# A change to a kernel

A Trainium2 kernel in raw Bass for eight cores. Each change is traced through the code before it is run; then its result is given, and at the end why.

## The inputs

From the reference program:

~~~python
kernel_name = 'mk_prb_d1_jaxref_1024_7b8ebb'
def setup_inputs(seed: int = 0):
    np.random.seed(seed)
    _w = jnp.asarray
    def _L0_attn_setup():
        import jax, jax.numpy as jnp
        import numpy as np
        key = jax.random.key(seed)
        k1, k2, k3 = jax.random.split(key, 3)
        N, S, D = (8, 2048, 1024)
        x = jax.random.normal(k1, (N, S, D), dtype=jnp.float32)
        std = np.sqrt(2.0 / D).astype(np.float32)
        w_lhs = jax.random.normal(k2, (1, 1, D), dtype=jnp.float32) * std
        w_rhs = jax.random.normal(k3, (1, 1, D), dtype=jnp.float32) * std
        return {'x': x, 'w_lhs': w_lhs, 'w_rhs': w_rhs}
    _L0_attn_in = _L0_attn_setup()
    def _L0_ffn_setup():
        import jax, jax.numpy as jnp
        import numpy as np
        TOP_K = 2
        key = jax.random.key(seed)
        k1, k2, k3, k4, k5 = jax.random.split(key, 5)
        B, S, D, F, E = (2, 1024, 1024, 2048, 8)
        return {'x': jax.random.normal(k1, (B, S, D), dtype=jnp.float32), 'router_kernel_DE': jax.random.normal(k2, (D, E), dtype=jnp.float32) * 0.02, 'kernel_gating_EDF': jax.random.normal(k3, (E, D, F), dtype=jnp.float32) * 0.02, 'kernel_up_EDF': jax.random.normal(k4, (E, D, F), dtype=jnp.float32) * 0.02, 'kernel_down_EFD': jax.random.normal(k5, (E, F, D), dtype=jnp.float32) * 0.02}
    _L0_ffn_in = _L0_ffn_setup()
    _d = {
        "L0_attn_x": _L0_attn_in["x"],
        "L0_attn_w_lhs": _L0_attn_in["w_lhs"],
        "L0_attn_w_rhs": _L0_attn_in["w_rhs"],
        "L0_ffn_router_kernel_DE": _L0_ffn_in["router_kernel_DE"],
        "L0_ffn_kernel_gating_EDF": _L0_ffn_in["kernel_gating_EDF"],
        "L0_ffn_kernel_up_EDF": _L0_ffn_in["kernel_up_EDF"],
        "L0_ffn_kernel_down_EFD": _L0_ffn_in["kernel_down_EFD"],
    }
    _x0 = _d["L0_attn_x"]
    _d["L0_attn_x"] = jax.random.normal(jax.random.fold_in(jax.random.key(seed), 1), (16, 2048, 1024), dtype=_x0.dtype)
    del _x0
    return _d
~~~

## The kernel

This version passes the check below. Parts that the changes do not touch are left out, as marked.

~~~python
import numpy as np
import ml_dtypes
import concourse.bass as bass
import concourse.mybir as mybir
from concourse.bass_utils import run_bass_kernel_spmd
from contextlib import ExitStack
F32 = mybir.dt.float32
BF16 = mybir.dt.bfloat16
I32 = mybir.dt.int32
U32 = mybir.dt.uint32
AF = mybir.ActivationFunctionType
ALU = mybir.AluOpType
AX = mybir.AxisListType
B, S, D, FF, NE = 16, 2048, 1024, 2048, 8
NCORES = 8
NSEQ = B // NCORES
TOKENS = NSEQ * S
NT = TOKENS // 128
LNT = S // 128
NDC = D // 128
NFC = FF // 128
EPS = 1e-5
NP0 = LNT // 2
RSQRT_BITS = float(0x5f3759df)
BLK = 256
NB = (2 * TOKENS - NE) // BLK + NE
NSL = NB * BLK // 128
NGU = 8
NGD = 4
PADROWS = 256
SKIP = 65536.0
class Count:
    def __init__(self):
        self.n = 0
    def up(self, by=1):
        self.n += by
        return by
def build_nc():
    nc = bass.Bass("TRN2", target_bir_lowering=False)
    x_h = nc.dram_tensor("x", [TOKENS, D], F32, kind="ExternalInput").ap()
    wl_h = nc.dram_tensor("wl", [128, NDC], F32, kind="ExternalInput").ap()
    wr_h = nc.dram_tensor("wr", [128, NDC], F32, kind="ExternalInput").ap()
    rt_h = nc.dram_tensor("rt", [128, NDC * NE], F32, kind="ExternalInput").ap()
    wgu_h = nc.dram_tensor("wgu", [NE * NGU * 128, 4096], F32, kind="ExternalInput").ap()
    wd_h = nc.dram_tensor("wd", [NE * NGD * 128, 4096], F32, kind="ExternalInput").ap()
    cb_h = nc.dram_tensor("cb", [128, 384], BF16, kind="ExternalInput").ap()
    cf_h = nc.dram_tensor("cf", [128, 384], F32, kind="ExternalInput").ap()
    tab0_h = nc.dram_tensor("tab0", [128, 2 * NSL], F32, kind="ExternalInput").ap()
    out_h = nc.dram_tensor("out", [TOKENS + PADROWS, D], F32, kind="ExternalOutput").ap()
    tabd = nc.dram_tensor("tabd", [128 * NSL, 2], F32, kind="Internal").ap()
    xnd = nc.dram_tensor("xnd", [TOKENS, D], BF16, kind="Internal").ap()
    with ExitStack() as ctx:
        E = ctx.enter_context
        base = nc.sbuf_base
        at = {"off": (base + 31) // 32 * 32}
        def place(name, cols, dt, offset=None):
            size = cols * (2 if dt == BF16 else 4)
            if offset is None:
                offset = at["off"]
                at["off"] = offset + (size + 31) // 32 * 32
            return nc.alloc_sbuf_tensor_at(name, [128, cols], dt, offset=offset)
        a0 = at["off"]
        wgu = place("wgu_sb", NGU * 4096, BF16)
# ... lines 64 to 69 left out
        y_sb = [place(f"y_sb{i}", 2 * D, F32, b0 + 8192 + 8192 * i) for i in range(2)]
# ... lines 71 to 73 left out
        c0 = at["off"]
        wd = place("wd_sb", NGD * 4096, BF16)
        x_sb = [place(f"x_sb{i}", D, F32, c0 + 4096 * i) for i in range(4)]
        r_at = c0 + 16384
        logits = place("logits", NT * NE, F32, r_at)
        za = place("za", NT * NE, F32, r_at + 1024)
        zb = place("zb", NT * NE, F32, r_at + 2048)
        zc = place("zc", NT * NE, F32, r_at + 3072)
# ... lines 82 to 86 left out
        posi = place("posi", 2 * NT, I32, r_at + 8704)
        small = place("small", 640, F32, r_at + 9216)
        ejt = place("ejt", NB * (NE - 1), F32, r_at + 13440)
        rsrc = place("rsrc", 4 * NT, F32, r_at + 11776)
        tabs = place("tabs", 2 * NSL, F32, r_at + 12288)
        xg = [place(f"xg{i}", 2 * D, BF16) for i in range(2)]
        xt = [place(f"xt{i}", NDC * BLK, BF16) for i in range(2)]
        attn = place("attn", S, BF16)
# ... lines 95 to 101 left out
        cb = place("cb_sb", 384, BF16)
        cf = place("cf_sb", 384, F32)
        wl_sb = place("wl_sb", NDC, F32)
        wr_sb = place("wr_sb", NDC, F32)
        wlr = place("wlr", NDC, F32)
        rt_bf = place("rt_bf", NDC * NE, BF16)
        pidx = place("pidx", 2 * NT, U32)
        gidx = place("gidx", NSL, U32)
        sidx = place("sidx", NSL, U32)
        wrow = place("wrow", NSL, F32)
        igu = place("igu", NB * NGU, U32)
        idn = place("idn", NB * NGD, U32)
        assert at["off"] <= nc.sbuf_usable_end, at["off"]
        ident, ustrict, ones = cb[:, 0:128], cb[:, 128:256], cb[:, 256:384]
        tokid, kk, ecol = cf[:, 0:NT], cf[:, 128:144], cf[:, 144:152]
        epsc = cf[:, 300:301]
        jrow = cf[:, 160:160 + NB]
        gu_off = cf[:, 256:256 + NGU]
        d_off = cf[:, 264:264 + NGD]
        PS = [E(nc.psum_tensor(f"PS{i}", [128, 512], F32)) for i in range(8)]
        SB, AB, TF = PS[0:4], PS[4:6], PS[6:8]
        TB = [t[:].bitcast(BF16) for t in TF]
        GB = PS[0:3]
        DB = [PS[4], PS[5], PS[3], PS[7]]
        def sem(name):
            return E(nc.semaphore(name))
        d_const = sem("d_const")
        d_rt = sem("d_rt")
        d_x0 = [sem(f"d_x0_{i}") for i in range(NP0)]
        d_tab = sem("d_tab")
        d_tabs = sem("d_tabs")
        d_x = [sem(f"d_x{i}") for i in range(4)]
        d_xn = sem("d_xn")
        d_xr = [sem(f"d_xr{i}") for i in range(2)]
# ... lines 136 to 141 left out
        d_y = sem("d_y")
        v_c = sem("v_c")
# ... lines 144 to 148 left out
        v_at = sem("v_at")
        v_av = sem("v_av")
        v_z = sem("v_z")
        v_dd = sem("v_dd")
        v_m = sem("v_m")
        v_cum = sem("v_cum")
        v_pos = sem("v_pos")
        v_idx = sem("v_idx")
        v_h = sem("v_h")
        v_xt = sem("v_xt")
# ... lines 159 to 167 left out
        a_y = sem("a_y")
        t_tr = sem("t_tr")
        t_lg = sem("t_lg")
        t_s = sem("t_s")
        t_at = sem("t_at")
        t_av = sem("t_av")
        t_cum = sem("t_cum")
# ... lines 175 to 177 left out
        NQ = NT
        N_CONST = 4
        Q_LOG = (3, 7, 11, 15)
        Q_CUM = 19
        Q_IDX = 30
        def x_ready(n):
            m = n - LNT
            return d_x[m % 4], 16 * (m // 4 + 1)
        def fm_ready(n):
            if n < LNT:
                return (v_fm, n // 2 + 1) if n % 2 == 0 else (a_fm, n // 2 + 1)
            return a_fm, NP0 + n - LNT + 1
        def ln_pair(q):
            return q < 2 * NP0 and q % 2 == 0
        def fm3(s):
            return xn_fm[s][:].rearrange("p (dc t) -> p dc t", dc=NDC)
        def a3(t):
            return t[:].rearrange("p (t e) -> p t e", e=NE)
        def over_e(ap):
            return ap.unsqueeze(2).broadcast_to([128, NT, NE])
        def over_t(ap):
            return ap.unsqueeze(1).broadcast_to([128, NT, NE])
        def sync_prog(sp):
            def load_pair(i):
                sp.dma_start(out=x0_sb[i][:].rearrange("p (t d) -> p t d", t=2),
                             in_=x_h[i * 256:(i + 1) * 256, :].rearrange("(t p) d -> p t d", p=128)).then_inc(d_x0[i], 16)
            def load_x(n):
                s, _ = x_ready(n)
                sp.dma_start(out=x_sb[n % 4][:], in_=x_h[n * 128:(n + 1) * 128, :]).then_inc(s, 16)
            load_pair(0)
            sp.dma_start(out=cf[:], in_=cf_h).then_inc(d_const, 16)
# ... lines 209 to 215 left out
            def ln_tile(n):
                sp.wait_ge(a_xn, n + 1)
                s, tc = n // LNT, n % LNT
                sp.dma_start(out=xnd[n * 128:(n + 1) * 128, :], in_=xn_tm[s][:, tc * D:(tc + 1) * D]).then_inc(d_xn, 16)
                if LNT <= n < NT - 4:
                    load_x(n + 4)
            def load_res(q):
                if q >= 2:
                    sp.wait_ge(d_out[q % 2], 16 * (q // 2))
                sp.dma_start(out=xr[q % 2][:], in_=x_h[q * 128:(q + 1) * 128, :]).then_inc(d_xr[q % 2], 16)
            for n in range(LNT):
                ln_tile(n)
            load_res(0)
            load_res(1)
            for q in range(NQ):
# ... lines 231 to 233 left out
                if q >= 1:
                    sp.wait_ge(v_av, q)
                    sp.dma_start(out=out_h[(q - 1) * 128:q * 128, :], in_=xr[(q - 1) % 2][:]).then_inc(d_out[(q - 1) % 2], 16)
                    if q + 1 < NQ:
                        load_res(q + 1)
            sp.wait_ge(v_av, NQ)
            sp.dma_start(out=out_h[(NQ - 1) * 128:NQ * 128, :], in_=xr[(NQ - 1) % 2][:]).then_inc(d_out[(NQ - 1) % 2], 16)
            for i in range(2):
                sp.wait_ge(d_out[i], 16 * (NQ // 2))
            sp.wait_ge(d_y, 64 * NB)
        def gpsimd_prog(pool):
            last_tok = pool.to_reg(TOKENS - 1)
            last_gu = pool.to_reg(NE * NGU * 128 - 1)
            last_d = pool.to_reg(NE * NGD * 128 - 1)
            pool.dma_start(out=rt_bf[:], in_=rt_h).then_inc(d_rt, 16)
            pool.dma_start(out=tabd.rearrange("(p s) k -> p (s k)", p=128), in_=tab0_h).then_inc(d_tab, 16)
            pool.wait_ge(t_av, LNT)
            for g in range(NGU):
                pool.dma_start(out=wgu[:, g * 4096:(g + 1) * 4096], in_=wgu_h[g * 128:(g + 1) * 128, :]).then_inc(d_gu0, 16)
            pool.wait_ge(v_pos, 1)
            pool.wait_ge(d_tab, 16)
            for col in range(2 * NT):
                pool.indirect_dma_start(
                    out=tabd[:, :], out_offset=bass.IndirectOffsetOnAxis(ap=pidx[:, col:col + 1], axis=0),
                    in_=rsrc[:, 2 * col:2 * col + 2], in_offset=None).then_inc(d_tab, 16)
            pool.wait_ge(d_tab, 16 * (2 * NT + 1))
            pool.dma_start(out=tabs[:], in_=tabd.rearrange("(p s) k -> p (s k)", p=128)).then_inc(d_tabs, 16)
            def gather(j):
                for i in range(2):
                    c = 2 * j + i
                    pool.indirect_dma_start(
                        out=xg[j % 2][:, i * D:(i + 1) * D], out_offset=None, in_=xnd[:, :],
                        in_offset=bass.IndirectOffsetOnAxis(ap=gidx[:, c:c + 1], axis=0),
                        bounds_check=last_tok, oob_is_err=False).then_inc(d_xg[j % 2], 16)
            def add_rows(j, part):
                i, half = part // 2, part % 2
                if part == 0:
                    pool.wait_ge(a_y, 4 * (j + 1))
                    if j > 0:
                        pool.wait_ge(d_y, 64 * j)
                    else:
                        pool.wait_ge(d_out[0], 16 * (NQ // 2))
                        pool.wait_ge(d_out[1], 16 * (NQ // 2))
                c = 2 * j + i
                pool.indirect_dma_start(
                    out=out_h[:, :], out_offset=bass.IndirectOffsetOnAxis(ap=sidx[:, c:c + 1], axis=0),
                    in_=y_sb[j % 2][:, i * D + half * 512:i * D + (half + 1) * 512], in_offset=None,
                    element_offset=half * 512, compute_op=ALU.add).then_inc(d_y, 16)
            pool.wait_ge(v_idx, 1)
            pool.wait_ge(d_xn, 16 * NT)
            gather(0)
            gather(1)
            for g in range(NGD):
                pool.dma_start(out=wd[:, g * 4096:(g + 1) * 4096], in_=wd_h[g * 128:(g + 1) * 128, :]).then_inc(d_wd0, 16)
            for j in range(NB):
                if j + 2 < NB:
                    pool.wait_ge(t_xt, 2 * (j + 1))
                    gather(j + 2)
                if j > 0:
                    add_rows(j - 1, 0)
                    if j + 1 == NB:
                        for part in range(1, 4):
                            add_rows(j - 1, part)
                if j + 1 < NB:
                    for g in range(NGU):
                        pool.wait_ge(t_gu, j * NFC + 2 * g + 2)
                        c = (j + 1) * NGU + g
                        pool.indirect_dma_start(
                            out=wgu[:, g * 4096:(g + 1) * 4096], out_offset=None, in_=wgu_h[:, :],
                            in_offset=bass.IndirectOffsetOnAxis(ap=igu[:, c:c + 1], axis=0),
                            bounds_check=last_gu, oob_is_err=False).then_inc(d_gu[g], 16)
                        if j > 0 and g in (1, 3, 5):
                            add_rows(j - 1, g // 2 + 1)
                    for g in range(NGD):
                        pool.wait_ge(t_d, j * NFC + 4 * g + 4)
                        c = (j + 1) * NGD + g
                        pool.indirect_dma_start(
                            out=wd[:, g * 4096:(g + 1) * 4096], out_offset=None, in_=wd_h[:, :],
                            in_offset=bass.IndirectOffsetOnAxis(ap=idn[:, c:c + 1], axis=0),
                            bounds_check=last_d, oob_is_err=False).then_inc(d_wd[g], 16)
            for part in range(4):
                add_rows(NB - 1, part)
        def vector_prog(v):
            c = Count()
            v.wait_ge(d_const, 16 * N_CONST)
            v.tensor_tensor(wlr[:], wl_sb[:], wr_sb[:], op=ALU.mult).then_inc(v_wlr, 1)
            def stats0(i):
                v.wait_ge(d_x0[i], 16)
                for k in range(4):
                    v.bn_stats(st0[:, 24 * i + 6 * k:24 * i + 6 * k + 6],
                               x0_sb[i][:, k * 512:(k + 1) * 512]).then_inc(v_c, c.up())
                v.wait_ge(v_c, c.n)
                for k in range(2):
                    n = 2 * i + k
                    ins = v.bn_aggr(st0[:, 192 + 2 * n:194 + 2 * n], st0[:, 12 * n:12 * n + 12])
                ins.then_inc(v_var, 1)
            def rstd0(i):
                v.wait_ge(a_sq, i + 1)
# ... lines 332 to 335 left out
                v.scalar_tensor_tensor(st0[:, 240 + 2 * i:242 + 2 * i], mean, -1.0, rstd,
                                       op0=ALU.mult, op1=ALU.mult).then_inc(v_st, 1)
            def fm0(n):
                v.wait_ge(t_tr, n + 1)
                v.tensor_copy(fm3(0)[:, :, n * 128:(n + 1) * 128],
                              TB[n % 2].rearrange("p (dc t) -> p dc t", dc=NDC)).then_inc(v_fm, 1)
# ... lines 342 to 375 left out
            def row_max(q):
                for kt in range(4):
                    v.wait_ge(t_s, 4 * q + kt + 1)
                    v.reduce_max(astat[:, kt:kt + 1], SB[kt][:], axis=AX.X).then_inc(v_c, c.up())
                v.wait_ge(v_c, c.n)
                o = 8 + q % 2
                v.reduce_max(astat[:, o:o + 1], astat[:, 0:4], axis=AX.X, negate=True).then_inc(v_mx, 1)
            def add_attn(q):
                o = 12 + 4 * (q % 2)
                v.wait_ge(a_exp, q + 1)
                v.reduce_sum(astat[:, 20:21], astat[:, o:o + 4], axis=AX.X).then_inc(v_c, c.up())
                v.wait_ge(v_c, c.n)
                v.reciprocal(astat[:, 21:22], astat[:, 20:21]).then_inc(v_c, c.up())
                v.wait_ge(d_xr[q % 2], 16 * (q // 2 + 1))
                v.wait_ge(t_av, q + 1)
                v.wait_ge(v_c, c.n)
                for dh in range(2):
                    part = xr[q % 2][:, dh * 512:(dh + 1) * 512]
                    i = v.scalar_tensor_tensor(part, AB[dh][:], astat[:, 21:22], part, op0=ALU.mult, op1=ALU.add)
                i.then_inc(v_av, 1)
            def copy_attn_t(q):
                for half in range(2):
                    v.wait_ge(t_at, 2 * q + half + 1)
                    if half == 0 and q > 0:
                        v.wait_ge(t_av, q)
                    v.tensor_copy(attn_t[:, half * 1024:(half + 1) * 1024], TB[half]).then_inc(v_at, 1)
# ... lines 402 to 409 left out
            def route_a():
                v.wait_ge(a_lg, 5)
                v.tensor_reduce(m1, a3(logits), axis=AX.X, op=ALU.max, negate=True).then_inc(v_c, c.up())
                v.wait_ge(v_c, c.n)
                v.tensor_tensor(a3(za), a3(logits), over_e(m1), op=ALU.add).then_inc(v_z, 1)
# ... lines 415 to 431 left out
            def route_c():
                v.wait_ge(v_c, c.n)
                v.scalar_tensor_tensor(zb[:], mask1[:], -2.0, za[:], op0=ALU.mult, op1=ALU.add).then_inc(v_c, c.up())
                v.wait_ge(v_c, c.n)
                v.tensor_reduce(m2, a3(zb), axis=AX.X, op=ALU.max).then_inc(v_c, c.up())
                v.wait_ge(v_c, c.n)
                v.tensor_tensor(dd, m2, m1, op=ALU.subtract).then_inc(v_dd, 1)
                v.tensor_tensor(a3(za), a3(zb), over_e(m2), op=ALU.is_ge).then_inc(v_c, c.up())
                v.wait_ge(v_c, c.n)
                v.tensor_tensor(a3(zc), a3(za), over_t(ecol), op=ALU.mult).then_inc(v_c, c.up())
                v.wait_ge(v_c, c.n)
                v.tensor_reduce(cm, a3(zc), axis=AX.X, op=ALU.max).then_inc(v_c, c.up())
                v.wait_ge(v_c, c.n)
                v.tensor_tensor(a3(mask2), a3(zc), over_e(cm), op=ALU.is_ge).then_inc(v_c, c.up())
                v.wait_ge(v_c, c.n)
                v.tensor_tensor(msum[:], mask1[:], mask2[:], op=ALU.add).then_inc(v_m, 1)
            def take_counts():
                v.wait_ge(t_cum, 1)
                v.tensor_copy(cum[:], TF[0][:, 0:NT * NE])
                v.tensor_copy(tot[:], TF[1][:, 0:NT * NE]).then_inc(v_cum, 1)
            def route_d():
                v.wait_ge(a_ed, 1)
                v.tensor_scalar(cm, se, 1.0, None, op0=ALU.add).then_inc(v_c, c.up())
                v.wait_ge(v_c, c.n)
                v.reciprocal(w1, cm).then_inc(v_c, c.up())
                v.wait_ge(v_c, c.n)
                v.tensor_tensor(w2, se, w1, op=ALU.mult).then_inc(v_c, c.up())
                v.wait_ge(v_c, c.n)
                r4 = rsrc[:].rearrange("p (w n k) -> p w n k", w=2, k=2)
                for which, w in enumerate((w1, w2)):
                    v.tensor_copy(r4[:, which, :, 0], tokid)
                    v.tensor_copy(r4[:, which, :, 1], w).then_inc(v_c, c.up())
                v.wait_ge(v_cum, 1)
                src, dst = tot, za
                for k in (1, 2, 4, 8, 16):
                    v.wait_ge(v_c, c.n)
                    v.tensor_copy(dst[:, 0:k * NE], src[:, 0:k * NE])
                    v.tensor_tensor(dst[:, k * NE:], src[:, k * NE:], src[:, 0:(NT - k) * NE], op=ALU.add).then_inc(v_c, c.up())
                    src, dst = dst, (zb if dst is za else za)
                v.wait_ge(v_c, c.n)
                v.tensor_copy(cnt, za[:, (NT - 1) * NE:]).then_inc(v_c, c.up())
                v.wait_ge(v_c, c.n)
                v.tensor_tensor(zc[:], za[:], tot[:], op=ALU.subtract).then_inc(v_c, c.up())
                v.wait_ge(v_c, c.n)
                v.tensor_tensor(cum[:], cum[:], zc[:], op=ALU.add).then_inc(v_c, c.up())
            def route_e():
                v.wait_ge(v_c, c.n)
                over = za[:, 0:128].rearrange("p (e k) -> p e k", k=16)
                v.tensor_tensor(over, cnt.unsqueeze(2).broadcast_to([128, NE, 16]),
                                kk.unsqueeze(1).broadcast_to([128, NE, 16]), op=ALU.is_gt).then_inc(v_c, c.up())
                v.wait_ge(v_c, c.n)
                v.tensor_reduce(nb, over, axis=AX.X, op=ALU.add).then_inc(v_c, c.up())
                src, dst = nb, be
                for k in (1, 2, 4):
                    v.wait_ge(v_c, c.n)
                    v.tensor_copy(dst[:, 0:k], src[:, 0:k])
                    v.tensor_tensor(dst[:, k:], src[:, k:], src[:, 0:NE - k], op=ALU.add).then_inc(v_c, c.up())
                    src, dst = dst, (tb if dst is be else be)
                v.wait_ge(v_c, c.n)
                v.tensor_tensor(rs, be, nb, op=ALU.subtract).then_inc(v_c, c.up())
                v.wait_ge(v_c, c.n)
                v.tensor_scalar(rs, rs, float(BLK), None, op0=ALU.mult).then_inc(v_c, c.up())
                v.wait_ge(v_c, c.n)
                v.tensor_tensor(a3(cum), a3(cum), over_t(rs), op=ALU.add).then_inc(v_c, c.up())
                v.wait_ge(v_c, c.n)
                v.tensor_tensor(zb[:], cum[:], mask1[:], op=ALU.mult)
                v.tensor_tensor(zc[:], cum[:], mask2[:], op=ALU.mult).then_inc(v_c, c.up())
                v.wait_ge(v_c, c.n)
                v.tensor_reduce(lo[:, 0:NT], a3(zb), axis=AX.X, op=ALU.add)
                v.tensor_reduce(lo[:, NT:], a3(zc), axis=AX.X, op=ALU.add).then_inc(v_c, c.up())
                v.wait_ge(v_c, c.n)
                v.tensor_copy(posi[:], lo).then_inc(v_c, c.up())
                v.wait_ge(v_c, c.n)
                v.tensor_scalar(za[:, 0:2 * NT].bitcast(I32), posi[:], 127, None, op0=ALU.bitwise_and)
                v.tensor_scalar(za[:, 2 * NT:4 * NT].bitcast(I32), posi[:], 7, None, op0=ALU.logical_shift_right).then_inc(v_c, c.up())
                v.wait_ge(v_c, c.n)
                v.tensor_copy(lo, za[:, 0:2 * NT].bitcast(I32))
                v.tensor_copy(hi, za[:, 2 * NT:4 * NT].bitcast(I32)).then_inc(v_c, c.up())
                v.wait_ge(v_c, c.n)
                v.scalar_tensor_tensor(pidx[:], lo, float(NSL), hi, op0=ALU.mult, op1=ALU.add).then_inc(v_pos, 1)
            def route_f():
                v.wait_ge(v_c, c.n)
                e3 = ejt[:].rearrange("p (j e) -> p j e", e=NE - 1)
                v.tensor_tensor(e3, be[:, 0:NE - 1].unsqueeze(1).broadcast_to([128, NB, NE - 1]),
                                jrow.unsqueeze(2).broadcast_to([128, NB, NE - 1]), op=ALU.is_le).then_inc(v_c, c.up())
                ej, same = zb[:, 0:NB], zb[:, 64:64 + NB]
                v.wait_ge(v_c, c.n)
                v.tensor_reduce(ej, e3, axis=AX.X, op=ALU.add).then_inc(v_c, c.up())
                v.wait_ge(v_c, c.n)
                v.tensor_tensor(same[:, 1:NB], ej[:, 1:NB], ej[:, 0:NB - 1], op=ALU.is_equal).then_inc(v_c, c.up())
                v.wait_ge(v_c, c.n)
                v.memset(same[:, 0:1], 0.0)
                v.tensor_scalar(zc[:, 0:NB], ej, float(128 * NGU), None, op0=ALU.mult)
                v.tensor_scalar(zc[:, 64:64 + NB], ej, float(128 * NGD), None, op0=ALU.mult).then_inc(v_c, c.up())
                v.wait_ge(v_c, c.n)
                v.scalar_tensor_tensor(za[:, 0:NB], same, SKIP, zc[:, 0:NB], op0=ALU.mult, op1=ALU.add)
                v.scalar_tensor_tensor(za[:, 64:64 + NB], same, SKIP, zc[:, 64:64 + NB], op0=ALU.mult, op1=ALU.add).then_inc(v_c, c.up())
                v.wait_ge(v_c, c.n)
                v.tensor_tensor(igu[:].rearrange("p (j g) -> p j g", g=NGU),
                                za[:, 0:NB].unsqueeze(2).broadcast_to([128, NB, NGU]),
                                gu_off.unsqueeze(1).broadcast_to([128, NB, NGU]), op=ALU.add)
                v.tensor_tensor(idn[:].rearrange("p (j g) -> p j g", g=NGD),
                                za[:, 64:64 + NB].unsqueeze(2).broadcast_to([128, NB, NGD]),
                                d_off.unsqueeze(1).broadcast_to([128, NB, NGD]), op=ALU.add).then_inc(v_c, c.up())
            def tables():
                v.wait_ge(d_tabs, 16)
                t3 = tabs[:].rearrange("p (s k) -> p s k", k=2)
                v.tensor_copy(sidx[:], t3[:, :, 0])
                v.tensor_scalar(gidx[:], t3[:, :, 0], float(TOKENS - 1), None, op0=ALU.min)
                v.tensor_copy(wrow[:], t3[:, :, 1]).then_inc(v_idx, 1)
            stats0(0)
            for i in range(NP0):
                if i + 1 < NP0:
# ... lines 545 to 550 left out
            for q in range(NQ):
# ... lines 552 to 563 left out
                    route_d()
                if q == 21:
                    route_e()
                if q == 22:
                    route_f()
                if q == Q_IDX:
                    tables()
                if q + 1 < NQ:
                    row_max(q + 1)
                if q == Q_CUM:
                    take_counts()
            add_attn(NQ - 1)
            def rows_t(j, i):
                v.wait_ge(t_xt, 2 * j + i + 1)
                v.tensor_copy(xt[j % 2][:].rearrange("p (dc t) -> p dc t", dc=NDC)[:, :, i * 128:(i + 1) * 128],
                              TB[0].rearrange("p (dc t) -> p dc t", dc=NDC)).then_inc(v_xt, 1)
            rows_t(0, 0)
            rows_t(0, 1)
            for j in range(NB):
                for fc in range(NFC):
                    k = j * NFC + fc
                    v.wait_ge(a_si, k + 1)
                    v.tensor_tensor(h_sb[:, fc * BLK:(fc + 1) * BLK], sg_sb[k % 3][:], GB[k % 3][:, BLK:2 * BLK],
                                    op=ALU.mult).then_inc(v_h, 1)
                    if j + 1 < NB and fc == 8:
                        rows_t(j + 1, 0)
                if j + 1 < NB:
                    rows_t(j + 1, 1)
        def scalar_prog(s):
            def sqrt0(i):
                s.wait_ge(v_var, i + 1)
                var = st0[:, 192 + 4 * i:196 + 4 * i].rearrange("p (i k) -> p i k", k=2)[:, :, 1]
                s.activation(st0[:, 224 + 2 * i:226 + 2 * i], var, AF.Sqrt, bias=epsc).then_inc(a_sq, 1)
            def norm0(n):
                s.wait_ge(v_st, n // 2 + 1)
                s.activation(xn_tm0[:, n * D:(n + 1) * D], x0_sb[n // 2][:, n % 2 * D:(n % 2 + 1) * D], AF.Identity,
                             bias=st0[:, 240 + n:241 + n], scale=st0[:, 224 + n:225 + n]).then_inc(a_xn, 1)
            def ln_norm(n):
                o = 32 * (n // 2 % 2)
                tc = n % LNT
                s.wait_ge(v_st, n // 2 + 1)
                s.activation(xn_tm1[:, tc * D:(tc + 1) * D], x_sb[n % 4][:], AF.Identity,
                             bias=lstat[:, o + 30 + n % 2:o + 31 + n % 2],
                             scale=lstat[:, o + 28 + n % 2:o + 29 + n % 2]).then_inc(a_xn, 1)
            def ln_fm(n):
                sq, tc = n // LNT, n % LNT
                s.wait_ge(t_tr, n + 1)
                s.copy(fm3(sq)[:, :, tc * 128:(tc + 1) * 128],
                       TB[n % 2].rearrange("p (dc t) -> p dc t", dc=NDC)).then_inc(a_fm, 1)
# ... lines 613 to 650 left out
            for q in range(NQ):
# ... lines 652 to 661 left out
                if q in Q_LOG:
                    k = Q_LOG.index(q)
                    s.wait_ge(t_lg, k + 2)
                    s.copy(logits[:, (LNT + 4 * k) * NE:(LNT + 4 * k + 4) * NE], TF[0][:, 0:4 * NE]).then_inc(a_lg, 1)
                if q == 16:
                    s.wait_ge(v_z, 1)
                    s.activation(zb[:], za[:], AF.Exp).then_inc(a_ez, 1)
                if q == 18:
                    s.wait_ge(v_dd, 1)
                    s.activation(small[:, 192:224], small[:, 96:128], AF.Exp).then_inc(a_ed, 1)
            for j in range(NB):
# ... lines 673 to 679 left out
                    s.activation(sg_sb[k % 3][:], GB[k % 3][:, 0:BLK], AF.Silu).then_inc(a_si, 1)
                s.wait_ge(t_d, (j + 1) * NFC)
                if j >= 2:
                    s.wait_ge(d_y, 64 * (j - 1))
                for i in range(2):
                    for half in range(2):
                        s.activation(y_sb[j % 2][:, i * D + half * 512:i * D + (half + 1) * 512], DB[2 * i + half][:],
                                     AF.Copy, scale=wrow[:, 2 * j + i:2 * j + i + 1]).then_inc(a_y, 1)
        def tensor_prog(t):
            def ln_tr(n):
                sq, tc = n // LNT, n % LNT
                t.wait_ge(a_xn, n + 1)
                for dc in range(NDC):
                    i = t.transpose(TB[n % 2][:, dc * 128:(dc + 1) * 128],
                                    xn_tm[sq][:, tc * D + dc * 128:tc * D + (dc + 1) * 128], ident)
                i.then_inc(t_tr, 1)
# ... lines 696 to 717 left out
            def rows_t(j, i):
                if i == 0:
                    t.wait_ge(d_xg[j % 2], 32 * (j // 2 + 1))
                if 2 * j + i > 0:
                    t.wait_ge(v_xt, 2 * j + i)
                for dc in range(NDC):
                    ins = t.transpose(TB[0][:, dc * 128:(dc + 1) * 128],
                                      xg[j % 2][:, i * D + dc * 128:i * D + (dc + 1) * 128], ident)
                ins.then_inc(t_xt, 1)
# ... lines 727 to 745 left out
            for q in range(NQ):
                t.wait_ge(a_exp, q + 1)
                if q > 0:
                    t.wait_ge(v_at, 2 * q)
                elif q == 0:
                    t.wait_ge(v_fm, NP0)
# ... lines 752 to 755 left out
                    t.wait_ge(a_lg, Q_LOG.index(q - 1) + 2)
                if q == Q_CUM + 1:
                    t.wait_ge(v_cum, 1)
                for half in range(2):
                    for k in range(8):
                        kc = half * 8 + k
                        i = t.transpose(TB[half][:, k * 128:(k + 1) * 128], attn[:, kc * 128:(kc + 1) * 128], ident)
# ... lines 763 to 765 left out
                if ln_pair(q):
                    for n in (LNT + q, LNT + q + 1):
                        t.wait_ge(v_at, 2 * q + n % 2 + 1)
                        ln_tr(n)
                if q in Q_LOG:
                    t.wait_ge(v_at, 2 * q + 1)
                    for k in range(4):
                        i = log_tile(LNT + 4 * Q_LOG.index(q) + k, TF[0][:, k * NE:(k + 1) * NE])
                    i.then_inc(t_lg, 1)
                if q == Q_CUM:
                    t.wait_ge(v_at, 2 * q + 2)
                    t.wait_ge(v_m, 1)
                    t.matmul(TF[0][:, 0:NT * NE], ustrict, msum[:], start=True, stop=True)
                    t.matmul(TF[1][:, 0:NT * NE], ones, msum[:], start=True, stop=True).then_inc(t_cum, 1)
                if q > 0:
                    t.wait_ge(v_av, q)
                elif q == 0:
                    t.wait_ge(a_lg, 1)
                sq = q // LNT
                for kc in range(16):
                    if kc % 8 == 0:
                        t.wait_ge(v_at, 2 * q + kc // 8 + 1)
                    for dh in range(2):
                        i = t.matmul(AB[dh][:], attn_t[:, kc * 128:(kc + 1) * 128],
# ... lines 790 to 840 left out
_NC_CACHE = {}
def _get_nc():
    if 0 not in _NC_CACHE:
        _NC_CACHE[0] = build_nc()
    return _NC_CACHE[0]
def constants():
    p = np.arange(128)
    cb = np.zeros((128, 384), dtype=ml_dtypes.bfloat16)
    cb[:, 0:128] = np.eye(128)
    cb[:, 128:256] = p[:, None] < p[None, :]
    cb[:, 256:384] = 1.0
    cf = np.zeros((128, 384), dtype=np.float32)
    cf[:, 0:NT] = 128 * np.arange(NT)[None, :] + p[:, None]
    cf[:, 128:144] = BLK * np.arange(16)[None, :]
    cf[:, 128] = -1.0
    cf[:, 144:152] = NE - np.arange(NE)[None, :]
    cf[:, 300] = EPS
    cf[:, 160:160 + NB] = np.arange(NB)[None, :]
    cf[:, 256:256 + NGU] = 128 * np.arange(NGU)[None, :] + p[:, None]
    cf[:, 264:264 + NGD] = 128 * np.arange(NGD)[None, :] + p[:, None]
    tab0 = np.zeros((128, NSL, 2), dtype=np.float32)
    tab0[:, :, 0] = TOKENS + p[:, None] + 128 * (np.arange(NSL) % 2)[None, :]
    return cb, cf, tab0.reshape(128, 2 * NSL)
def make_inputs(L0_attn_x, L0_attn_w_lhs, L0_attn_w_rhs, L0_ffn_router_kernel_DE,
                L0_ffn_kernel_gating_EDF, L0_ffn_kernel_up_EDF, L0_ffn_kernel_down_EFD):
    x = np.ascontiguousarray(np.asarray(L0_attn_x, dtype=np.float32))
    wl = np.ascontiguousarray(np.asarray(L0_attn_w_lhs, dtype=np.float32).reshape(NDC, 128).T)
    wr = np.ascontiguousarray(np.asarray(L0_attn_w_rhs, dtype=np.float32).reshape(NDC, 128).T)
    rt = np.asarray(L0_ffn_router_kernel_DE, dtype=np.float32).reshape(NDC, 128, NE)
    rt = np.ascontiguousarray(rt.transpose(1, 0, 2).reshape(128, NDC * NE))
    gu = np.empty((NE, NGU, 128, 2, 2, NDC, 128), dtype=np.float32)
    for which, w in enumerate((L0_ffn_kernel_gating_EDF, L0_ffn_kernel_up_EDF)):
        w = np.asarray(w, dtype=np.float32).reshape(NE, NDC, 128, NGU, 2, 128)
        gu[:, :, :, :, which] = w.transpose(0, 3, 2, 4, 1, 5)
    gu = gu.reshape(NE * NGU * 128, 4096)
    wd = np.asarray(L0_ffn_kernel_down_EFD, dtype=np.float32).reshape(NE, NGD, 4, 128, D)
    wd = np.ascontiguousarray(wd.transpose(0, 1, 3, 2, 4).reshape(NE * NGD * 128, 4096))
    cb, cf, tab0 = constants()
    in_maps = []
    for c in range(NCORES):
        xs = x[c * NSEQ:(c + 1) * NSEQ].reshape(TOKENS, D)
        in_maps.append(dict(x=np.ascontiguousarray(xs), wl=wl, wr=wr, rt=rt, wgu=gu, wd=wd, cb=cb, cf=cf, tab0=tab0))
    return in_maps
def kernel(L0_attn_x, L0_attn_w_lhs, L0_attn_w_rhs, L0_ffn_router_kernel_DE,
           L0_ffn_kernel_gating_EDF, L0_ffn_kernel_up_EDF, L0_ffn_kernel_down_EFD):
    in_maps = make_inputs(L0_attn_x, L0_attn_w_lhs, L0_attn_w_rhs, L0_ffn_router_kernel_DE,
                          L0_ffn_kernel_gating_EDF, L0_ffn_kernel_up_EDF, L0_ffn_kernel_down_EFD)
    nc = _get_nc()
    res = run_bass_kernel_spmd(nc, in_maps, core_ids=list(range(NCORES)))
    out = np.concatenate([np.asarray(r["out"], dtype=np.float32)[:TOKENS].reshape(NSEQ, S, D)
                          for r in res.results], axis=0)
    return out
~~~

## The check

Each version is built for the chip and then run in the instruction-level simulator with its race detector on. The run must end, and the outputs must be finite and agree with the reference within bounds. A version can fail by a data race, a semaphore race, a deadlock, NaN or inf, wrong values, a read of memory that it has not written, or a refusal by the build. The simulator fills memory that was never written with NaN and refuses most reads of bytes that still belong to an earlier tile.

## Change 1, to the kernel above

~~~diff
--- before.py
+++ after.py
@@ -45,9 +45,7 @@
     wd_h = nc.dram_tensor("wd", [NE * NGD * 128, 4096], F32, kind="ExternalInput").ap()
     cb_h = nc.dram_tensor("cb", [128, 384], BF16, kind="ExternalInput").ap()
     cf_h = nc.dram_tensor("cf", [128, 384], F32, kind="ExternalInput").ap()
-    tab0_h = nc.dram_tensor("tab0", [128, 2 * NSL], F32, kind="ExternalInput").ap()
     out_h = nc.dram_tensor("out", [TOKENS + PADROWS, D], F32, kind="ExternalOutput").ap()
-    tabd = nc.dram_tensor("tabd", [128 * NSL, 2], F32, kind="Internal").ap()
     xnd = nc.dram_tensor("xnd", [TOKENS, D], BF16, kind="Internal").ap()
     with ExitStack() as ctx:
         E = ctx.enter_context
@@ -87,8 +85,11 @@
         posi = place("posi", 2 * NT, I32, r_at + 8704)
         small = place("small", 640, F32, r_at + 9216)
         ejt = place("ejt", NB * (NE - 1), F32, r_at + 13440)
-        rsrc = place("rsrc", 4 * NT, F32, r_at + 11776)
-        tabs = place("tabs", 2 * NSL, F32, r_at + 12288)
+        hot = place("hot", 8 * NSL, BF16, c0)
+        vals = place("vals", NT * 2 * 5, BF16, c0 + 1280)
+        ol = place("ol", 8 * 128, BF16, c0 + 2048)
+        orr = place("orr", 8 * 5 * NSL, BF16, c0 + 4096)
+        acct = place("acct", 5 * NSL, F32, r_at + 11776)
         xg = [place(f"xg{i}", 2 * D, BF16) for i in range(2)]
         xt = [place(f"xt{i}", NDC * BLK, BF16) for i in range(2)]
         attn = place("attn", S, BF16)
@@ -105,7 +106,6 @@
         wr_sb = place("wr_sb", NDC, F32)
         wlr = place("wlr", NDC, F32)
         rt_bf = place("rt_bf", NDC * NE, BF16)
-        pidx = place("pidx", 2 * NT, U32)
         gidx = place("gidx", NSL, U32)
         sidx = place("sidx", NSL, U32)
         wrow = place("wrow", NSL, F32)
@@ -113,8 +113,8 @@
         idn = place("idn", NB * NGD, U32)
         assert at["off"] <= nc.sbuf_usable_end, at["off"]
         ident, ustrict, ones = cb[:, 0:128], cb[:, 128:256], cb[:, 256:384]
-        tokid, kk, ecol = cf[:, 0:NT], cf[:, 128:144], cf[:, 144:152]
-        epsc = cf[:, 300:301]
+        iota128, kk, ecol = cf[:, 0:128], cf[:, 128:144], cf[:, 144:152]
+        tileid, pcol, bigp, epsc = cf[:, 304:304 + NT], cf[:, 153:154], cf[:, 154:156], cf[:, 300:301]
         jrow = cf[:, 160:160 + NB]
         gu_off = cf[:, 256:256 + NGU]
         d_off = cf[:, 264:264 + NGD]
@@ -128,8 +128,6 @@
         d_const = sem("d_const")
         d_rt = sem("d_rt")
         d_x0 = [sem(f"d_x0_{i}") for i in range(NP0)]
-        d_tab = sem("d_tab")
-        d_tabs = sem("d_tabs")
         d_x = [sem(f"d_x{i}") for i in range(4)]
         d_xn = sem("d_xn")
         d_xr = [sem(f"d_xr{i}") for i in range(2)]
@@ -152,7 +150,8 @@
         v_dd = sem("v_dd")
         v_m = sem("v_m")
         v_cum = sem("v_cum")
-        v_pos = sem("v_pos")
+        v_oh = sem("v_oh")
+        v_acc = sem("v_acc")
         v_idx = sem("v_idx")
         v_h = sem("v_h")
         v_xt = sem("v_xt")
@@ -168,6 +167,7 @@
         a_y = sem("a_y")
         t_tr = sem("t_tr")
         t_lg = sem("t_lg")
+        t_oh = sem("t_oh")
         t_s = sem("t_s")
         t_at = sem("t_at")
         t_av = sem("t_av")
@@ -179,6 +179,7 @@
         N_CONST = 4
         Q_LOG = (3, 7, 11, 15)
         Q_CUM = 19
+        Q_OH = 22
         Q_IDX = 30
         def x_ready(n):
             m = n - LNT
@@ -240,24 +241,15 @@
             sp.dma_start(out=out_h[(NQ - 1) * 128:NQ * 128, :], in_=xr[(NQ - 1) % 2][:]).then_inc(d_out[(NQ - 1) % 2], 16)
             for i in range(2):
                 sp.wait_ge(d_out[i], 16 * (NQ // 2))
-            sp.wait_ge(d_y, 64 * NB)
+            sp.wait_ge(d_y, 32 * NB)
         def gpsimd_prog(pool):
             last_tok = pool.to_reg(TOKENS - 1)
             last_gu = pool.to_reg(NE * NGU * 128 - 1)
             last_d = pool.to_reg(NE * NGD * 128 - 1)
             pool.dma_start(out=rt_bf[:], in_=rt_h).then_inc(d_rt, 16)
-            pool.dma_start(out=tabd.rearrange("(p s) k -> p (s k)", p=128), in_=tab0_h).then_inc(d_tab, 16)
             pool.wait_ge(t_av, LNT)
             for g in range(NGU):
                 pool.dma_start(out=wgu[:, g * 4096:(g + 1) * 4096], in_=wgu_h[g * 128:(g + 1) * 128, :]).then_inc(d_gu0, 16)
-            pool.wait_ge(v_pos, 1)
-            pool.wait_ge(d_tab, 16)
-            for col in range(2 * NT):
-                pool.indirect_dma_start(
-                    out=tabd[:, :], out_offset=bass.IndirectOffsetOnAxis(ap=pidx[:, col:col + 1], axis=0),
-                    in_=rsrc[:, 2 * col:2 * col + 2], in_offset=None).then_inc(d_tab, 16)
-            pool.wait_ge(d_tab, 16 * (2 * NT + 1))
-            pool.dma_start(out=tabs[:], in_=tabd.rearrange("(p s) k -> p (s k)", p=128)).then_inc(d_tabs, 16)
             def gather(j):
                 for i in range(2):
                     c = 2 * j + i
@@ -265,20 +257,19 @@
                         out=xg[j % 2][:, i * D:(i + 1) * D], out_offset=None, in_=xnd[:, :],
                         in_offset=bass.IndirectOffsetOnAxis(ap=gidx[:, c:c + 1], axis=0),
                         bounds_check=last_tok, oob_is_err=False).then_inc(d_xg[j % 2], 16)
-            def add_rows(j, part):
-                i, half = part // 2, part % 2
-                if part == 0:
+            def add_rows(j, i):
+                if i == 0:
                     pool.wait_ge(a_y, 4 * (j + 1))
                     if j > 0:
-                        pool.wait_ge(d_y, 64 * j)
+                        pool.wait_ge(d_y, 32 * j)
                     else:
                         pool.wait_ge(d_out[0], 16 * (NQ // 2))
                         pool.wait_ge(d_out[1], 16 * (NQ // 2))
                 c = 2 * j + i
                 pool.indirect_dma_start(
                     out=out_h[:, :], out_offset=bass.IndirectOffsetOnAxis(ap=sidx[:, c:c + 1], axis=0),
-                    in_=y_sb[j % 2][:, i * D + half * 512:i * D + (half + 1) * 512], in_offset=None,
-                    element_offset=half * 512, compute_op=ALU.add).then_inc(d_y, 16)
+                    in_=y_sb[j % 2][:, i * D:(i + 1) * D], in_offset=None,
+                    compute_op=ALU.add).then_inc(d_y, 16)
             pool.wait_ge(v_idx, 1)
             pool.wait_ge(d_xn, 16 * NT)
             gather(0)
@@ -292,8 +283,7 @@
                 if j > 0:
                     add_rows(j - 1, 0)
                     if j + 1 == NB:
-                        for part in range(1, 4):
-                            add_rows(j - 1, part)
+                        add_rows(j - 1, 1)
                 if j + 1 < NB:
                     for g in range(NGU):
                         pool.wait_ge(t_gu, j * NFC + 2 * g + 2)
@@ -302,8 +292,8 @@
                             out=wgu[:, g * 4096:(g + 1) * 4096], out_offset=None, in_=wgu_h[:, :],
                             in_offset=bass.IndirectOffsetOnAxis(ap=igu[:, c:c + 1], axis=0),
                             bounds_check=last_gu, oob_is_err=False).then_inc(d_gu[g], 16)
-                        if j > 0 and g in (1, 3, 5):
-                            add_rows(j - 1, g // 2 + 1)
+                        if j > 0 and g == 4:
+                            add_rows(j - 1, 1)
                     for g in range(NGD):
                         pool.wait_ge(t_d, j * NFC + 4 * g + 4)
                         c = (j + 1) * NGD + g
@@ -311,8 +301,8 @@
                             out=wd[:, g * 4096:(g + 1) * 4096], out_offset=None, in_=wd_h[:, :],
                             in_offset=bass.IndirectOffsetOnAxis(ap=idn[:, c:c + 1], axis=0),
                             bounds_check=last_d, oob_is_err=False).then_inc(d_wd[g], 16)
-            for part in range(4):
-                add_rows(NB - 1, part)
+            for i in range(2):
+                add_rows(NB - 1, i)
         def vector_prog(v):
             c = Count()
             v.wait_ge(d_const, 16 * N_CONST)
@@ -456,11 +446,16 @@
                 v.reciprocal(w1, cm).then_inc(v_c, c.up())
                 v.wait_ge(v_c, c.n)
                 v.tensor_tensor(w2, se, w1, op=ALU.mult).then_inc(v_c, c.up())
-                v.wait_ge(v_c, c.n)
-                r4 = rsrc[:].rearrange("p (w n k) -> p w n k", w=2, k=2)
+                v4 = vals[:].rearrange("p (n w m) -> p n w m", w=2, m=5)
                 for which, w in enumerate((w1, w2)):
-                    v.tensor_copy(r4[:, which, :, 0], tokid)
-                    v.tensor_copy(r4[:, which, :, 1], w).then_inc(v_c, c.up())
+                    v.tensor_copy(v4[:, :, which, 0], pcol.broadcast_to([128, NT]))
+                    v.tensor_copy(v4[:, :, which, 1], tileid).then_inc(v_c, c.up())
+                    for k in range(3):
+                        v.wait_ge(v_c, c.n)
+                        v.tensor_copy(v4[:, :, which, 2 + k], w).then_inc(v_c, c.up())
+                        if k < 2:
+                            v.wait_ge(v_c, c.n)
+                            v.tensor_tensor(w, w, v4[:, :, which, 2 + k], op=ALU.subtract).then_inc(v_c, c.up())
                 v.wait_ge(v_cum, 1)
                 src, dst = tot, za
                 for k in (1, 2, 4, 8, 16):
@@ -505,10 +500,11 @@
                 v.tensor_scalar(za[:, 0:2 * NT].bitcast(I32), posi[:], 127, None, op0=ALU.bitwise_and)
                 v.tensor_scalar(za[:, 2 * NT:4 * NT].bitcast(I32), posi[:], 7, None, op0=ALU.logical_shift_right).then_inc(v_c, c.up())
                 v.wait_ge(v_c, c.n)
-                v.tensor_copy(lo, za[:, 0:2 * NT].bitcast(I32))
-                v.tensor_copy(hi, za[:, 2 * NT:4 * NT].bitcast(I32)).then_inc(v_c, c.up())
-                v.wait_ge(v_c, c.n)
-                v.scalar_tensor_tensor(pidx[:], lo, float(NSL), hi, op0=ALU.mult, op1=ALU.add).then_inc(v_pos, 1)
+                for which in range(2):
+                    v.tensor_copy(lo.rearrange("p (n w) -> p n w", w=2)[:, :, which],
+                                  za[:, which * NT:(which + 1) * NT].bitcast(I32))
+                    v.tensor_copy(hi.rearrange("p (n w) -> p n w", w=2)[:, :, which],
+                                  za[:, (2 + which) * NT:(3 + which) * NT].bitcast(I32)).then_inc(v_c, c.up())
             def route_f():
                 v.wait_ge(v_c, c.n)
                 e3 = ejt[:].rearrange("p (j e) -> p j e", e=NE - 1)
@@ -533,12 +529,42 @@
                 v.tensor_tensor(idn[:].rearrange("p (j g) -> p j g", g=NGD),
                                 za[:, 64:64 + NB].unsqueeze(2).broadcast_to([128, NB, NGD]),
                                 d_off.unsqueeze(1).broadcast_to([128, NB, NGD]), op=ALU.add).then_inc(v_c, c.up())
+            def one_hots(k):
+                if k > 0:
+                    v.wait_ge(t_oh, k)
+                v.wait_ge(v_c, c.n)
+                col = slice(8 * k, 8 * k + 8)
+                h3 = hot[:].rearrange("p (i s) -> p i s", i=8)
+                v.tensor_tensor(h3, hi[:, col].unsqueeze(2).broadcast_to([128, 8, NSL]),
+                                iota128[:, 0:NSL].unsqueeze(1).broadcast_to([128, 8, NSL]), op=ALU.is_equal).then_inc(v_c, c.up())
+                v.tensor_tensor(ol[:].rearrange("p (i r) -> p i r", i=8), lo[:, col].unsqueeze(2).broadcast_to([128, 8, 128]),
+                                iota128.unsqueeze(1).broadcast_to([128, 8, 128]), op=ALU.is_equal)
+                v.wait_ge(v_c, c.n)
+                o4 = orr[:].rearrange("p (i m s) -> p i m s", i=8, m=5)
+                v3 = vals[:, 40 * k:40 * k + 40].rearrange("p (i m) -> p i m", m=5)
+                for m in range(5):
+                    ins = v.tensor_tensor(o4[:, :, m, :], h3, v3[:, :, m].unsqueeze(2).broadcast_to([128, 8, NSL]), op=ALU.mult)
+                ins.then_inc(v_oh, 1)
+            def take_one_hots(k):
+                v.wait_ge(t_oh, k + 1)
+                if k == 0:
+                    v.tensor_copy(acct[:], TF[0][:, 0:5 * NSL]).then_inc(v_acc, 1)
+                else:
+                    v.wait_ge(v_acc, k)
+                    v.tensor_tensor(acct[:], acct[:], TF[0][:, 0:5 * NSL], op=ALU.add).then_inc(v_acc, 1)
             def tables():
-                v.wait_ge(d_tabs, 16)
-                t3 = tabs[:].rearrange("p (s k) -> p s k", k=2)
-                v.tensor_copy(sidx[:], t3[:, :, 0])
-                v.tensor_scalar(gidx[:], t3[:, :, 0], float(TOKENS - 1), None, op0=ALU.min)
-                v.tensor_copy(wrow[:], t3[:, :, 1]).then_inc(v_idx, 1)
+                v.wait_ge(v_acc, 8)
+                tok, t2 = acct[:, 0:NSL], acct[:, NSL:2 * NSL]
+                v.scalar_tensor_tensor(za[:, 0:NSL], t2, 128.0, tok, op0=ALU.mult, op1=ALU.add).then_inc(v_c, c.up())
+                v.tensor_tensor(zb[:, 0:NSL], acct[:, 2 * NSL:3 * NSL], acct[:, 3 * NSL:4 * NSL], op=ALU.add).then_inc(v_c, c.up())
+                v.tensor_scalar(zc[:, 0:NSL], t2, 0.0, None, op0=ALU.is_equal).then_inc(v_c, c.up())
+                v.wait_ge(v_c, c.n)
+                v.tensor_tensor(wrow[:], zb[:, 0:NSL], acct[:, 4 * NSL:5 * NSL], op=ALU.add)
+                v.tensor_scalar(gidx[:], za[:, 0:NSL], -128.0, 0.0, op0=ALU.add, op1=ALU.max)
+                pads = zc[:, 0:NSL].rearrange("p (j i) -> p j i", i=2)
+                v.tensor_tensor(pads, pads, bigp.unsqueeze(1).broadcast_to([128, NB, 2]), op=ALU.mult).then_inc(v_c, c.up())
+                v.wait_ge(v_c, c.n)
+                v.scalar_tensor_tensor(sidx[:], za[:, 0:NSL], -128.0, zc[:, 0:NSL], op0=ALU.add, op1=ALU.add).then_inc(v_idx, 1)
             stats0(0)
             for i in range(NP0):
                 if i + 1 < NP0:
@@ -564,14 +590,18 @@
                     route_d()
                 if q == 21:
                     route_e()
-                if q == 22:
+                if q == 31:
                     route_f()
+                if Q_OH <= q < Q_OH + 8:
+                    one_hots(q - Q_OH)
                 if q == Q_IDX:
                     tables()
                 if q + 1 < NQ:
                     row_max(q + 1)
                 if q == Q_CUM:
                     take_counts()
+                if Q_OH <= q < Q_OH + 8:
+                    take_one_hots(q - Q_OH)
             add_attn(NQ - 1)
             def rows_t(j, i):
                 v.wait_ge(t_xt, 2 * j + i + 1)
@@ -680,7 +710,7 @@
                     s.activation(sg_sb[k % 3][:], GB[k % 3][:, 0:BLK], AF.Silu).then_inc(a_si, 1)
                 s.wait_ge(t_d, (j + 1) * NFC)
                 if j >= 2:
-                    s.wait_ge(d_y, 64 * (j - 1))
+                    s.wait_ge(d_y, 32 * (j - 1))
                 for i in range(2):
                     for half in range(2):
                         s.activation(y_sb[j % 2][:, i * D + half * 512:i * D + (half + 1) * 512], DB[2 * i + half][:],
@@ -756,6 +786,8 @@
                     t.wait_ge(a_lg, Q_LOG.index(q - 1) + 2)
                 if q == Q_CUM + 1:
                     t.wait_ge(v_cum, 1)
+                if Q_OH < q <= Q_OH + 8:
+                    t.wait_ge(v_acc, q - Q_OH)
                 for half in range(2):
                     for k in range(8):
                         kc = half * 8 + k
@@ -777,6 +809,13 @@
                     t.wait_ge(v_m, 1)
                     t.matmul(TF[0][:, 0:NT * NE], ustrict, msum[:], start=True, stop=True)
                     t.matmul(TF[1][:, 0:NT * NE], ones, msum[:], start=True, stop=True).then_inc(t_cum, 1)
+                if Q_OH <= q < Q_OH + 8:
+                    t.wait_ge(v_at, 2 * q + 1)
+                    t.wait_ge(v_oh, q - Q_OH + 1)
+                    for k in range(8):
+                        i = t.matmul(TF[0][:, 0:5 * NSL], ol[:, k * 128:(k + 1) * 128],
+                                     orr[:, k * 5 * NSL:(k + 1) * 5 * NSL], start=(k == 0), stop=(k == 7))
+                    i.then_inc(t_oh, 1)
                 if q > 0:
                     t.wait_ge(v_av, q)
                 elif q == 0:
@@ -850,7 +889,11 @@
     cb[:, 128:256] = p[:, None] < p[None, :]
     cb[:, 256:384] = 1.0
     cf = np.zeros((128, 384), dtype=np.float32)
-    cf[:, 0:NT] = 128 * np.arange(NT)[None, :] + p[:, None]
+    cf[:, 0:128] = p[None, :]
+    cf[:, 153] = p
+    cf[:, 154] = TOKENS + 128 + p
+    cf[:, 155] = TOKENS + 256 + p
+    cf[:, 304:304 + NT] = np.arange(1, NT + 1)[None, :]
     cf[:, 128:144] = BLK * np.arange(16)[None, :]
     cf[:, 128] = -1.0
     cf[:, 144:152] = NE - np.arange(NE)[None, :]
@@ -858,9 +901,7 @@
     cf[:, 160:160 + NB] = np.arange(NB)[None, :]
     cf[:, 256:256 + NGU] = 128 * np.arange(NGU)[None, :] + p[:, None]
     cf[:, 264:264 + NGD] = 128 * np.arange(NGD)[None, :] + p[:, None]
-    tab0 = np.zeros((128, NSL, 2), dtype=np.float32)
-    tab0[:, :, 0] = TOKENS + p[:, None] + 128 * (np.arange(NSL) % 2)[None, :]
-    return cb, cf, tab0.reshape(128, 2 * NSL)
+    return cb, cf
 def make_inputs(L0_attn_x, L0_attn_w_lhs, L0_attn_w_rhs, L0_ffn_router_kernel_DE,
                 L0_ffn_kernel_gating_EDF, L0_ffn_kernel_up_EDF, L0_ffn_kernel_down_EFD):
     x = np.ascontiguousarray(np.asarray(L0_attn_x, dtype=np.float32))
@@ -875,11 +916,11 @@
     gu = gu.reshape(NE * NGU * 128, 4096)
     wd = np.asarray(L0_ffn_kernel_down_EFD, dtype=np.float32).reshape(NE, NGD, 4, 128, D)
     wd = np.ascontiguousarray(wd.transpose(0, 1, 3, 2, 4).reshape(NE * NGD * 128, 4096))
-    cb, cf, tab0 = constants()
+    cb, cf = constants()
     in_maps = []
     for c in range(NCORES):
         xs = x[c * NSEQ:(c + 1) * NSEQ].reshape(TOKENS, D)
-        in_maps.append(dict(x=np.ascontiguousarray(xs), wl=wl, wr=wr, rt=rt, wgu=gu, wd=wd, cb=cb, cf=cf, tab0=tab0))
+        in_maps.append(dict(x=np.ascontiguousarray(xs), wl=wl, wr=wr, rt=rt, wgu=gu, wd=wd, cb=cb, cf=cf))
     return in_maps
 def kernel(L0_attn_x, L0_attn_w_lhs, L0_attn_w_rhs, L0_ffn_router_kernel_DE,
            L0_ffn_kernel_gating_EDF, L0_ffn_kernel_up_EDF, L0_ffn_kernel_down_EFD):
~~~

### Trace

1. The diff, hunk by hunk.
   - DRAM: `tab0` and `tabd` go.
   - SBUF: `rsrc`, `tabs` and `pidx` go. `hot`, `vals`, `ol` and `orr` are placed from `c0`; `acct` at `r_at + 11776`.
   - `cf` views: `iota128`, `tileid`, `pcol` and `bigp` are added, `tokid` goes.
   - Semaphores: `d_tab`, `d_tabs` and `v_pos` go; `v_oh`, `v_acc` and `t_oh` come; `Q_OH = 22`.
   - Pool: the table scatter goes, `add_rows` makes two DMAs per block, and `d_y` counts 32 per block.
   - Vector: `route_d` builds `vals`, `route_e` reorders `lo`/`hi`, `one_hots`, `take_one_hots` and a new `tables` come, and `route_f` moves from q=22 to q=31.
   - Scalar: the `d_y` wait is scaled.
   - Tensor: one-hot matmuls into TF[0], and a `v_acc` wait.
   - Host: new `cf` columns, no `tab0`.

2. Sizes. TOKENS=4096, NT=32, NB=(8192-8)//256+8=39, NSL=78. `hot` is 8*78*2=1248 B below 1280. `vals` is 640 B, ending at c0+1920. `ol` is 2048 B, c0+2048 to 4096. `orr` is 3120*2=6240 B, ending at c0+10336. `acct` is 1560 B, r_at+11776 to 13336, below `ejt` at 13440. `ejt` is 1092 B, ending at r_at+14532. With r_at=c0+16384, everything sits inside `wd`, c0 to c0+32768. No overlap among the new tensors.

3. `cf` columns: 0–127, 128–143, 144–151, 153, 154–155, 160–198, 256–263, 264–267, 300 and 304–335. They are disjoint and below 384, and the host writes each one.

4. `vals`. Does the dropped wait before the loop let `w1` change while `w2` is computed from it? The first two copies read only `pcol` and `tileid`, and `v.wait_ge(v_c, c.n)` at k=0 covers the `w2` write before `w` is read or altered. Each subtract is followed by the next trip's wait. Values up to 127 and 32 are exact in bf16, and three bf16 parts carry the weight. Under these bytes lies x_sb[0]; route_d starts after `a_ed`, set by Scalar at q=18. The exact lines of the LN reads are left out, but the last x_sb tile is n=31, and `ln_pair` ends at q=14.

5. Index order. `lo` and `hi` become (n, w), so columns 8k..8k+7 are tiles 4k..4k+3 with both choices. `vals[:, 40k:40k+40]` has the same (n, w) order with m=5. For k=0 that is 0–39, for k=4 160–199, for k=7 280–319. The matmul gives row `lo`, column m*78+`hi`: 390 fp32, 1560 B, within one 2 KiB bank as the Trainium skill's "PSUM — Partial Sum Buffer" requires. bf16 operands, start at k=0 only: one group, nothing else open in TF[0].

6. TF[0] hand-over at q=22. Transposes into TB[0] are copied out with `v_at` 45; the tensor side does `t.wait_ge(v_at, 2 * q + 1)` = 45, then `v_oh` 1, then eight matmuls, `t_oh` 1. Vector waits `t_oh` 1 and copies to `acct`, `v_acc` 1. At q=23 the tensor side waits `v_acc` 1 before transposing again. At q=29: `v_oh` 8, `t_oh` 8, `v_acc` 8; at q=30 the tensor wait is 8. `tables` waits 8 as well. Is there a cycle? Apart from Vector's own `v_c`, `one_hots(q)` waits only on `t_oh` of the previous q, and the tensor wait on `v_oh` follows its transposes. The unseen lines around the score matmuls are not guessed at. What is printed shows no circle.

7. `ol` rewritten while the array reads it? `one_hots(k)` waits `t_oh` k first, the completion of the last matmul of the previous trip. `ol` carries no increment of its own, but the last multiply, later on Vector, raises `v_oh`; the queue is strict FIFO by the skill's "TensorE: Matmul & The Clock Gate" page. That closes it.

8. `tables` arithmetic. A real slot: t2 = tile+1, 128*t2 + p - 128 = token. A pad: t2=0, za=0, zc=1, multiplied by 4096+128+p or 4096+256+p, so sidx = 4096+p or 4224+p, inside the 4352 rows. gidx for a pad is max(-128,0)=0. wrow is 0. Correct.

9. `d_y`. Two DMAs per block give 32. `add_rows(j, 0)` waits 32*j; Scalar at j=2 waits 32, at j=38 waits 32*37; the end waits 32*39. In the Pool loop part 0 comes first and part 1 at g==4; j=38 issues part 1 of block 37 directly, then both of block 38. Counts agree.

10. `route_f` now runs after `tables`. Which waits went with its old place? Vector at q=30 ends `tables` with `.then_inc(v_idx, 1)`. Then come row_max(31), and at q=31 `if q == 31: route_f()`. Formerly `route_f` at q=22 preceded `v_idx` on the same queue, so `v_idx` covered both its outputs and its scratch.

11. Pool after `v_idx`: `pool.wait_ge(v_idx, 1)`, `pool.wait_ge(d_xn, 16 * NT)`, gather(0), gather(1), then `pool.dma_start(out=wd[:, g * 4096:(g + 1) * 4096], ...)` for g=0..3. `d_xn` was complete long before, since all normalisation is over before q=30. The gathers carry no wait either at this point. So the four loads may be issued while Vector is still at q=30 or q=31.

12. Bytes. Each g covers 8192 B: g=2 is c0+16384 to 24576, which is r_at+0 to 8192; g=3 is r_at+8192 to 16384. `route_f` reads `be`, a view used beside the other routing scratch (its own line is left out), writes `ejt` at r_at+13440 (inside g=3), and writes and reads `zb` (r_at+2048), `zc` (r_at+3072) and `za` (r_at+1024), all inside g=2. Is there any wait that puts these after or before the loads? `route_f` begins with `v.wait_ge(v_c, c.n)`, Vector's own count; Vector's steps in between concern scores and attention, not `d_wd0`. In the other direction, the loads wait on nothing after `v_idx`. Both directions are open.

13. Could timing save it? A race is the absence of order, whatever the timing. It is also close in time: the loads follow two gathers, while Vector goes through the row maxima of q=31 and the attention work before `route_f`. The engines run unsynchronised except by semaphores (the skill's "Trainium Architecture — The Big Picture"). Beyond the race, `igu` and `idn` could be computed from scratch overwritten by weights.

14. Remaining place: Pool reads `igu` at j=0 after `t_gu` 2. That chain runs through the tensor side's FFN, whose waits are left out; Vector's rows_t comes after `route_f`, so it may well be ordered. Not decisive.

15. Weighing. Slots, PSUM hand-over, indices and `d_y` hold. The move of `route_f` behind `v_idx` leaves its scratch in `wd` unprotected against the first `wd` loads; no printed line orders them, on any schedule. Corrupted expert indices would be a later consequence. The forecast is a data race between the `wd` DMA and `route_f` on `ejt`, `za`, `zb` and `zc`.

Verdict before the run: it fails with a data race (chance of passing: 4 in 100).

### Result

The version read memory that it had not written, or went out of bounds.

~~~text
RuntimeError: Attempt to read data for sbuf tensor zb_69 (id: 32) accessed memory that's potentially conflicting with
  - wd_sb_62 (line 59, 
~~~

## Trying a fix

Steps 10 to 12 found it: zb_69 is the `zb` scratch that `route_f` reads at q=31, and wd_sb_62 is `wd`, loaded over it after `v_idx`. The message is cut after "line 59,". `route_f` must precede `tables`; q=30 does that and follows the last `one_hots`.

~~~diff
--- before.py
+++ after.py
@@ -555,4 +555,5 @@
             def tables():
                 v.wait_ge(v_acc, 8)
+                v.wait_ge(v_c, c.n)
                 tok, t2 = acct[:, 0:NSL], acct[:, NSL:2 * NSL]
                 v.scalar_tensor_tensor(za[:, 0:NSL], t2, 128.0, tok, op0=ALU.mult, op1=ALU.add).then_inc(v_c, c.up())
@@ -591,5 +592,5 @@
                 if q == 21:
                     route_e()
-                if q == 31:
+                if q == 30:
                     route_f()
                 if Q_OH <= q < Q_OH + 8:
~~~

At q=30 the code runs `route_f` before `tables`, so `v_idx` again follows every use of `ejt`, `za`, `zb` and `zc`, and also covers `igu` and `idn`. The added `v_c` wait keeps `tables` from rewriting `za` under the last additions; its count is already issued, so it cannot block. No space is added. The remaining risk is a second fault in the one-hot part or in left-out lines. Chance of passing: 88 in 100.

The patched version passed the check.

The pass confirms that `route_f` at q=30, with the added wait, removes the refused read; the patched version was not run on a chip. It cures the fault and keeps the one-hot tables. `route_f` no longer runs behind `v_idx`, so `tables` and the loads now follow it. The `v_c` wait was not tested alone, so the run does not prove it necessary. Some lines are left out, among them the one that defines `be`, so the printed code alone does not rule out every other fault.

## Why change 1 failed

The stated check refuses most reads of bytes that still belong to an earlier tile, and the message names `zb` as the tensor read and `wd` as the one in conflict. A DMA that takes over scratch bytes has to be ordered after the scratch's last use, here by semaphore waits. Before change 1, `route_f` at q=22 preceded `v_idx` on the same Vector queue, which protected the same load lines.

A chip could be harmed: as step 13 notes, engines synchronise only through semaphores, and none orders the loads against `route_f`. Block indices or the first expert's down weights could be corrupted (not run).

The trace in hindsight. Steps 10 to 12 reached the cause. Step 15 and the verdict went wrong in naming the form. Step 13's "A race is the absence of order, whatever the timing" is true, but step 15 turns it into a forecast of a race report without weighing the other stated check, the refusal of most reads of bytes that still belong to an earlier tile.

The printed code pointed there: `wd` and `zb` are different names placed over the same bytes, and `route_f` writes `zb` and then reads it several times. A g=2 write landing between a `zb` write and its read would explain the message; the cut message does not show which read it was.

The sizes, one-hot order, pad rows and `d_y` counts recount correctly. Step 14 is a side question left open; it does not bear on the failure.

To carry over. When a block of work moves past the semaphore increment that releases its scratch bytes to a DMA under another name, check every later read and write of that scratch. Expect the ownership check as well as the race detector to be able to report it.
